# A change to a kernel

A Trainium2 kernel in Tile. Each change is traced through the code before it is run; then its result is given, and at the end why.

## The inputs

From the reference program:

~~~python
kernel_name = 'mk_adaln_d1_jaxref_r8_563a82'
_drawn_inputs = setup_inputs
def setup_inputs(seed: int=0):
    np.random.seed(seed)
    _w = jnp.asarray
    def _L0_attn_setup():
        import jax, jax.numpy as jnp
        import numpy as np
        D_HEAD = 64
        MASK_FILL = -1000000.0
        key = jax.random.key(seed)
        ks = jax.random.split(key, 5)
        batch, seq, d_model, n_heads, d_head = (4, 256, 128, 16, D_HEAD)
        bound_qkv = float(np.sqrt(6.0 / (d_model + n_heads * d_head)))
        bound_out = float(np.sqrt(6.0 / (d_head + n_heads * d_model)))
        return {'resid': jax.random.normal(ks[0], (batch, seq, d_model), dtype=jnp.float32), 'W_Q': jax.random.uniform(ks[1], (d_model, n_heads, d_head), jnp.float32, -bound_qkv, bound_qkv), 'W_K': jax.random.uniform(ks[2], (d_model, n_heads, d_head), jnp.float32, -bound_qkv, bound_qkv), 'W_V': jax.random.uniform(ks[3], (d_model, n_heads, d_head), jnp.float32, -bound_qkv, bound_qkv), 'W_out': jax.random.uniform(ks[4], (d_head, n_heads, d_model), jnp.float32, -bound_out, bound_out), 'b_out': jnp.zeros((d_model,), dtype=jnp.float32)}
    _L0_attn_in = _L0_attn_setup()
    def _L0_ffn_setup():
        import jax, jax.numpy as jnp
        import numpy as np
        from jax import lax
        D = 128
        H = 512
        E = 8
        TOPK = 2
        key = jax.random.key(seed)
        ks = jax.random.split(key, 7)
        s = 0.02
        return {'x': jax.random.normal(ks[0], (2, 256, D), dtype=jnp.float32), 'W1': jax.random.normal(ks[1], (E, D, H), dtype=jnp.float32) * s, 'b1': jnp.zeros((E, H), dtype=jnp.float32), 'W2': jax.random.normal(ks[2], (E, H, D), dtype=jnp.float32) * s, 'b2': jnp.zeros((E, D), dtype=jnp.float32), 'Wr': jax.random.normal(ks[3], (D, E), dtype=jnp.float32) * s, 'br': jnp.zeros((E,), dtype=jnp.float32)}
    _L0_ffn_in = _L0_ffn_setup()
    _L0_c = _w((lambda *s: np.random.randn(*s).astype(np.float32) * 0.05)(16, 128))
    _L0_wmod = _w((lambda *s: np.random.randn(*s).astype(np.float32) * 0.05)(128, 6 * 128) * 128 ** (-0.5))
    _d = {'L0_attn_resid': _L0_attn_in['resid'], 'L0_attn_W_Q': _L0_attn_in['W_Q'], 'L0_attn_W_K': _L0_attn_in['W_K'], 'L0_attn_W_V': _L0_attn_in['W_V'], 'L0_attn_W_out': _L0_attn_in['W_out'], 'L0_attn_b_out': _L0_attn_in['b_out'], 'L0_ffn_W1': _L0_ffn_in['W1'], 'L0_ffn_b1': _L0_ffn_in['b1'], 'L0_ffn_W2': _L0_ffn_in['W2'], 'L0_ffn_b2': _L0_ffn_in['b2'], 'L0_ffn_Wr': _L0_ffn_in['Wr'], 'L0_ffn_br': _L0_ffn_in['br'], 'L0_c': _L0_c, 'L0_wmod': _L0_wmod}
    _x0 = _d['L0_attn_resid']
    _d['L0_attn_resid'] = jax.random.normal(jax.random.fold_in(jax.random.key(seed), 1), (16, 512, 128), dtype=_x0.dtype)
    del _x0
    return _d
def setup_inputs(seed=0):
    import zlib
    import numpy as np
    out = dict(_drawn_inputs(seed))
    spreads = {'L0_attn_b_out': (0.0, 0.338),
     'L0_ffn_b1': (0.0, 0.8),
     'L0_ffn_b2': (0.0, 0.487),
     'L0_ffn_br': (0.0, 0.46)}
    factors = {'L0_attn_W_Q': 8.0,
     'L0_attn_W_K': 8.0,
     'L0_attn_W_V': 4.134,
     'L0_attn_W_out': 4.081,
     'L0_ffn_W1': 5.97,
     'L0_ffn_W2': 5.39,
     'L0_ffn_Wr': 3.655}
    for name, (base, spread) in spreads.items():
        noise = np.random.default_rng([zlib.crc32(name.encode()), seed]).standard_normal(out[name].shape)
        drawn = base * np.exp(spread * noise) if base else spread * noise
        out[name] = jnp.asarray(drawn.astype(out[name].dtype))
    for name, factor in factors.items():
        out[name] = (out[name] * factor).astype(out[name].dtype)
    return out
~~~

## The kernel

This version passes the check below. Parts that the changes do not touch are left out, as marked.

~~~python
from contextlib import ExitStack
import concourse.bass as bass
import concourse.tile as tile
from concourse import mybir
from concourse._compat import with_exitstack
from concourse.bass import ts
from concourse.masks import make_causal_mask, make_identity
FP = mybir.dt.float32
I32 = mybir.dt.int32
AF = mybir.ActivationFunctionType
ALU = mybir.AluOpType
AX = mybir.AxisListType
P = 128
EPS = 1e-5
MASKED = -1e30
@with_exitstack
def kernel_body(
    ctx: ExitStack,
    tc: tile.TileContext,
    resid: bass.AP,
    w_q: bass.AP,
    w_k: bass.AP,
# ... lines 23 to 34 left out
):
    nc = tc.nc
    B, S, D = resid.shape
    NH, DH = w_q.shape[1:]
    E, _, HID = w1.shape
    assert D == P and 2 * DH == P and S == 512 and NH == 16 and E == 8
    NT = S // P
    NP = NH // 2
    VH = 2 if NH * DH > 512 else 1
    VW = NH * DH // VH
    NHC = HID // P
    LAST = B - 1
    TT = 256
    C = TT // P
    NO_ROW = 1 << 24
    LATE, EARLY = B - 2, 48
    def tiles_after(elements):
        return 2 * elements * S // TT + E - 1
    assert 2 * LATE * S // TT >= EARLY
    NST = tiles_after(LATE) + tiles_after(B - LATE)
    RUN = 2 * B * S // TT + E // 2
    FRESH = S // TT
    ROWW = HID + NHC * D + D + NHC
    QSCALE = 1.0 / float(DH) ** 0.5
    const = ctx.enter_context(tc.tile_pool(name="const", bufs=1))
    work = ctx.enter_context(tc.tile_pool(name="work", bufs=2))
    small = ctx.enter_context(tc.tile_pool(name="small", bufs=3))
    ring = ctx.enter_context(tc.tile_pool(name="ring", bufs=4, space=bass.MemoryType.PSUM))
    def banks(name):
        return ring.tile([P, 2, 512], FP, tag="ring", name=name)
    def bank(name):
        return banks(name)[:, 0, :]
    rt = ctx.enter_context(tc.tile_pool(name="rt", bufs=1))
    dram = ctx.enter_context(tc.tile_pool(name="dram", bufs=1, space=bass.MemoryType.DRAM))
    ET = mybir.EngineType
    in_order = tc.manual_schedule(engines={ET.PE, ET.DVE, ET.Activation, ET.SP})
    in_order.__enter__()
    class Pinned:
        last, free = None, []
        def behind(self, ins, others):
            for other in others:
                tc.add_manual_dep(
                    ins,
                    other.name,
                    mybir.DependencyInfo(mybir.DependencyClass.NoSync, mybir.DependencyReason.DATA),
                    reason="program order",
                )
        def call(self, name, free, *args, **kw):
            made = getattr(nc.gpsimd, name)(*args, **kw)
            self.behind(made.ins, [self.last] if self.last else [])
            if free:
                self.free.append(made.ins)
            else:
                self.behind(made.ins, self.free)
                self.last, self.free = made.ins, []
            return made
        def __getattr__(self, name):
            return lambda *args, **kw: self.call(name, False, *args, **kw)
    gpsimd = Pinned()
    c_sb = const.tile([B, D], FP, name="c_sb")
    nc.sync.dma_start(out=c_sb, in_=c)
    x_tiles = {}
    def load_x(b):
        x = work.tile([P, NT, D], FP, tag="x", name=f"x_{b}", bufs=3)
        nc.sync.dma_start(out=x, in_=resid[b].rearrange("(t p) d -> p t d", p=P))
        x_tiles[b] = x
    load_x(0)
    wmod_sb = work.tile([P, 6, D], FP, tag="pT", name="wmod_sb")
    nc.scalar.dma_start(out=wmod_sb, in_=wmod.rearrange("k (j d) -> k j d", d=D))
    wq_sb = const.tile([P, NH * DH], FP, name="wq_sb")
    nc.sync.dma_start(out=wq_sb, in_=w_q.rearrange("d h k -> d (h k)"))
    wk_sb = const.tile([P, NH * DH], FP, name="wk_sb")
    nc.scalar.dma_start(out=wk_sb, in_=w_k.rearrange("d h k -> d (h k)"))
    wv_sb = const.tile([P, NH * DH], FP, name="wv_sb")
    nc.sync.dma_start(out=wv_sb, in_=w_v.rearrange("d h k -> d (h k)"))
    load_x(1)
    later = []
    def fill(a, value):
        later.append(lambda: gpsimd.memset(a, value))
    ident = const.tile([P, P], FP, name="ident")
    make_identity(nc, ident)
    half = const.tile([P, NT], FP, name="half")
    nc.gpsimd.memset(half, -0.5)
    mask = const.tile([P, S], FP, name="mask")
    nc.gpsimd.memset(mask, 0.0)
    make_causal_mask(nc, mask[:, S - P : S], MASKED)
    wo_sb = const.tile([P, NP, D], FP, name="wo_sb")
    bo_sb = const.tile([P, D], FP, name="bo_sb")
    br_sb = const.tile([P, E], FP, name="br_sb")
    wr_sb = const.tile([P, E], FP, name="wr_sb")
    b1_sb = const.tile([E * NHC, P], FP, name="b1_sb")
    def load_rest():
        wo_pairs = w_out.rearrange("c (n j) d -> j c n d", j=2)
        nc.sync.dma_start(out=b1_sb, in_=b1.rearrange("e (k p) -> (e k) p", p=P))
        for j in range(2):
            nc.sync.dma_start(out=wo_sb[j * DH : (j + 1) * DH], in_=wo_pairs[j])
        nc.sync.dma_start(out=bo_sb, in_=b_out.partition_broadcast(P))
        nc.sync.dma_start(out=br_sb, in_=b_r.partition_broadcast(P))
        nc.sync.dma_start(out=wr_sb, in_=w_r)
    sg = const.tile([B, D], FP, name="sg")
    nc.scalar.activation(sg, c_sb, AF.Exp, scale=-1.0)
    nc.vector.tensor_scalar_add(sg, sg, 1.0)
    nc.vector.reciprocal(sg, sg)
    nc.vector.tensor_mul(sg, sg, c_sb)
    ps = bank("ps_scT")
    nc.tensor.transpose(ps[:, :B], sg, ident[:B, :B])
    scT = const.tile([P, B], FP, name="scT")
    nc.vector.tensor_copy(scT, ps[:, :B])
    modT = const.tile([P, 2, B], FP, name="modT")
    def modulation():
        ps = bank("ps_mod")
        for k, j in enumerate((0, 1)):
            nc.tensor.matmul(ps[:, k * B : (k + 1) * B], wmod_sb[:, j, :], scT, start=True, stop=True)
        nc.vector.tensor_copy(modT.rearrange("p k b -> p (k b)"), ps[:, : 2 * B])
        nc.vector.tensor_scalar_add(modT[:, 1, :], modT[:, 1, :], 1.0)
    MODS = 4 * D
    mods_rows = dram.tile([B, MODS], FP, name="mods_rows")
    first_banks = {}
    def modulation_matmuls():
        ps = first_banks["mods"] = bank("ps_mods")
        for k, j in enumerate((2, 5, 3, 4)):
            nc.tensor.matmul(ps[:B, k * D : (k + 1) * D], scT, wmod_sb[:, j, :], start=True, stop=True)
    def modulation_rows():
        ps = first_banks.pop("mods")
        rows = work.tile([B, MODS], FP, tag="o", name="mods", bufs=1)
        size = work.tile([B, 2 * D], FP, tag="xn", name="gate_size")
        nc.vector.tensor_copy(rows, ps[:B])
        g = rows[:, : 2 * D]
        nc.vector.scalar_tensor_tensor(size, g, -1.0, g, ALU.mult, ALU.max)
        nc.vector.tensor_scalar_max(size, size, 0.25)
        nc.vector.tensor_scalar(g, g, 0.0, 2.0, ALU.is_ge, ALU.mult)
        nc.vector.scalar_tensor_tensor(g, g, -1.0, size, ALU.add, ALU.mult)
        nc.vector.tensor_scalar_add(rows[:, 3 * D :], rows[:, 3 * D :], 1.0)
        nc.sync.dma_start(out=mods_rows, in_=rows)
    mods = {}
    def load_mods(b):
        mods[b] = small.tile([P, MODS], FP, tag="mods", name=f"mods_{b}", bufs=2)
        nc.sync.dma_start(out=mods[b], in_=mods_rows[b].partition_broadcast(P))
    gates_b = {}
    def load_gate_b(b):
        gates_b[b] = small.tile([P, D], FP, tag="gate", name=f"gb_{b}", bufs=4)
        nc.sync.dma_start(out=gates_b[b], in_=mods_rows[b, D : 2 * D].partition_broadcast(P))
    b1T = const.tile([P, E * NHC], FP, name="b1T")
    def transposed_b1():
        ps = first_banks["b1"] = bank("ps_b1")
        nc.tensor.transpose(ps[:, : E * NHC], b1_sb, ident[: E * NHC, : E * NHC])
    def copied_b1():
        nc.vector.tensor_copy(b1T, first_banks.pop("b1")[:, : E * NHC])
    wall = dram.tile([E * P, ROWW], FP, name="wall")
    empty = const.tile([P, C, D + 1], FP, name="empty")
    fill(empty, 0.0)
    fill(empty.bitcast(I32)[:, :, D : D + 1], NO_ROW)
    hs = dram.tile([NST * TT, D + 1], FP, name="hs")
    ys = dram.tile([2 * B * S, D], FP, name="ys")
# ... lines 189 to 211 left out
    after = const.tile([P, P], FP, name="after")
    ones = const.tile([P, P], FP, name="ones")
    tile_rows = const.tile([P, FRESH], FP, name="tile_rows")
    tile_of = const.tile([P, 1], FP, name="tile_of")
    def numbers():
        gpsimd.affine_select(
            out=after, in_=after, pattern=[[-1, P]], base=0, channel_multiplier=1,
            compare_op=ALU.is_ge, fill=1.0,
        )
        gpsimd.iota(tile_rows, pattern=[[TT, FRESH]], base=0, channel_multiplier=0,
                    allow_small_or_imprecise_dtypes=True)
        gpsimd.iota(tile_of, pattern=[[0, 1]], base=0, channel_multiplier=1,
                    allow_small_or_imprecise_dtypes=True)
# ... lines 225 to 227 left out
    over_e = const.tile([P, NT, E], FP, name="over_e")
    fill(over_e, 1.0)
    fill(over_e[:, :, 0:1], 0.0)
    over_t = const.tile([P, E, NT + 1], FP, name="over_t")
# ... lines 232 to 234 left out
    evictions = []
    def layernorm(b, which, half_of):
        x = x_tiles[b]
        n = f"{b}_{which}"
        if half_of == 0:
            mv = small.tile([P, NT, nc.vector.BN_AGGR_DIM], FP, tag="mv", name=f"mv_{n}", bufs=2)
            rstd = small.tile([P, NT], FP, tag="rstd", name=f"rstd_{n}", bufs=2)
            xn = work.tile([P, NT, D], FP, tag="xn", name=f"xn_{n}")
            xn_tiles[b, which] = (xn, mv, rstd)
        xn, mv, rstd = xn_tiles[b, which]
        st = small.tile([P, 2, nc.vector.BN_STATS_DIM], FP, tag="st", name=f"st_{n}_{half_of}", bufs=2)
# ... lines 246 to 251 left out
    def deviation(b, which):
        _, _, rstd = xn_tiles[b, which]
        gpsimd.tensor_tensor(rstd, rstd, half, ALU.pow)
    def normalise(b, which, half_of):
        xn, mv, rstd = xn_tiles[b, which]
        for t in range(2 * half_of, 2 * half_of + 2):
            nc.vector.tensor_scalar(
                xn[:, t, :], x_tiles[b][:, t, :], mv[:, t, 0:1], rstd[:, t : t + 1], ALU.subtract, ALU.mult
            )
    H = P // 2
    def turned(name, rows):
        ps = banks(name)[:, :, : S // 2].rearrange("p h (t q) -> p t h q", q=H)
        for t in range(NT):
            for h in range(2):
                r = slice(h * H, (h + 1) * H)
                nc.tensor.transpose(ps[:, t, h, :], rows[r, t, :], ident[r, r])
        return ps
    def in_halves(hT):
        return hT.rearrange("p (t h q) -> p t h q", h=2, q=H)
    h2 = {}
    h2_rows = {b: dram.tile([S, D], FP, name=f"h2_rows_{b}") for b in range(B)}
    x_rows = {b: dram.tile([S, D], FP, name=f"x_rows_{b}") for b in range(B)}
    def in_rows(a):
        return a.rearrange("(t p) d -> p t d", p=P)
    def kept(a):
        return a.rearrange("(p t) d -> p t d", p=P)
    offs = {}
    def offset(b):
        _, mv, rstd = xn_tiles[b, 1]
        offs[b] = small.tile([P, NT], FP, tag="off", name=f"off_{b}", bufs=2)
        nc.vector.scalar_tensor_tensor(offs[b], mv[:, :, 0], -1.0, rstd, ALU.mult, ALU.mult)
    def second_norm(b):
        x = x_tiles[b]
        xn, _, rstd = xn_tiles.pop((b, 1))
        row = mods[b][:, 2 * D :]
        off = offs.pop(b)
        for t in range(NT):
            gpsimd.tensor_scalar(
                xn[:, t, :], x[:, t, :], rstd[:, t : t + 1], off[:, t : t + 1], ALU.mult, ALU.add
            )
        full = [P, NT, D]
        gpsimd.tensor_tensor(xn, xn, row[:, D:].unsqueeze(1).to_broadcast(full), ALU.mult)
        gpsimd.tensor_tensor(xn, xn, row[:, :D].unsqueeze(1).to_broadcast(full), ALU.add)
        h2[b] = xn
    def store(b):
        nc.sync.dma_start(out=kept(x_rows[b]), in_=x_tiles[b])
        nc.sync.dma_start(out=kept(h2_rows[b]), in_=h2[b])
    hT1 = {}
    v_tiles = {}
    qk_tiles = {}
    zT_tiles = {}
    pT_tiles = {}
    p_tiles = {}
    def project_qk(b, n):
        ps = banks(f"ps_qk_{b}_{n}")
        nc.tensor.matmul(ps[:, 0, :], wq_sb[:, ts(n, P)], hT1[b], start=True, stop=True)
        nc.tensor.matmul(ps[:, 1, :], wk_sb[:, ts(n, P)], hT1[b], start=True, stop=True)
        qk = work.tile([P, 2, S], FP, tag="qk", name=f"qk_{b}_{n}")
        qk_tiles[b, n] = qk
        evictions.append(lambda: nc.scalar.copy(qk, ps))
    def project_v(b, vh, half_of):
        if half_of == 0:
            v_tiles[b, vh] = work.tile([P, NT, VW], FP, tag="v", name=f"v_{b}_{vh}")
        v = v_tiles[b, vh]
        ps = banks(f"ps_v_{b}_{vh}_{half_of}")
        for k in range(2):
            t = 2 * half_of + k
            nc.tensor.matmul(ps[:, k, :], hT1[b][:, ts(t, P)], wv_sb[:, ts(vh, VW)], start=True, stop=True)
        evictions.append(lambda: nc.scalar.copy(v[:, 2 * half_of : 2 * half_of + 2, :], ps))
    def evict():
        while evictions:
            evictions.pop(0)()
    def scores(b, n, tiles):
        qk = qk_tiles[b, n]
        ps = banks(f"sc_{b}_{n}_{tiles[0]}")
        width = sum((i + 1) * P for i in tiles)
        p = work.tile([P, 2, width], FP, tag=f"p_{tiles[0]}", name=f"p_{b}_{n}_{tiles[0]}")
        off = 0
        for i in tiles:
            w = (i + 1) * P
            for j in range(2):
                r = slice(j * DH, (j + 1) * DH)
                nc.tensor.matmul(
                    ps[:, j, off : off + w], qk[r, 0, ts(i, P)], qk[r, 1, :w], start=True, stop=True
                )
            p_tiles[b, n, i] = (ps, p, slice(off, off + w))
            off += w
    stats = {}
    def masked_max(b, n, i):
        ps, p, r = p_tiles[b, n, i]
        nmax, den, rden = (
            small.tile([P, 2], FP, tag=f"{what}_{i}", name=f"{what}_{b}_{n}_{i}") for what in ("nmax", "den", "rden")
        )
        stats[b, n, i] = nmax, den, rden
        for j in range(2):
            masked = nc.vector.tensor_tensor_reduce(
# ... lines 348 to 351 left out
                scalar=-MASKED,
                op0=ALU.add,
                op1=ALU.min,
                accum_out=nmax[:, j : j + 1],
            )
        return masked.ins
    def exps(b, n, i):
        _, p, r = p_tiles[b, n, i]
        nmax, den, _ = stats[b, n, i]
        for j in range(2):
            nc.scalar.activation(
                p[:, j, r], p[:, j, r], AF.Exp, bias=nmax[:, j : j + 1], scale=-1.0, accum_out=den[:, j : j + 1]
            )
    def divide(b, n, i):
        _, p, r = p_tiles[b, n, i]
        _, den, rden = stats.pop((b, n, i))
        nc.vector.reciprocal(rden, den)
        for j in range(2):
            gpsimd.tensor_scalar(p[:, j, r], p[:, j, r], rden[:, j : j + 1], 1.0, ALU.mult, ALU.mult)
    def transposes(b, n, tiles):
        if tiles[0] == NT - 1:
            pT_tiles[b, n] = work.tile([P, NT, 2, S], FP, tag="pT", name=f"pT_{b}_{n}")
        pT = pT_tiles[b, n].rearrange("p t j s -> p (t j) s")
        ps = banks(f"ps_pT_{b}_{n}_{tiles[0]}").rearrange("p h (k q) -> p h k q", q=H)
        copies = []
        off = 0
        for i in tiles:
            _, p, r = p_tiles.pop((b, n, i))
            at = r.start
            for t in range(i + 1):
                for j in range(2):
                    for h in range(2):
                        rows = slice(h * H, (h + 1) * H)
                        nc.tensor.transpose(
                            ps[:, h, off + 2 * t + j, :],
                            p[rows, j, at + t * P : at + (t + 1) * P],
                            ident[rows, rows],
                        )
            copies.append((i, off))
            off += 2 * (i + 1)
        def copy(engine_copy):
            for i, off in copies:
                engine_copy(
                    pT[:, : 2 * (i + 1), ts(i, P)].rearrange("p k (h q) -> p k h q", h=2),
                    ps[:, :, off : off + 2 * (i + 1), :].rearrange("p h k q -> p k h q"),
                )
        return copy
    def z(b, n, ps=None):
# ... lines 400 to 403 left out
        for t in reversed(range(NT)):
            for own in (True, False)[: NT - t]:
                cols = slice(t * P, (t + 1) * P) if own else slice((t + 1) * P, S)
                for j in range(2):
                    nc.tensor.matmul(
                        ps[j * DH : (j + 1) * DH, cols],
                        v[:, t, col + j * DH : col + (j + 1) * DH],
                        pT[:, t, j, cols],
                        start=(t == NT - 1),
                        stop=(t == 0 and not own),
                    )
        zT = work.tile([P, S], FP, tag="zT", name=f"zT_{b}_{n}", bufs=NP + 2)
        zT_tiles[b, n] = zT
        return lambda: nc.scalar.copy(zT, ps)
    def attend(cur, prev, nxt, beside=None):
        beside = beside or {}
        def do(what):
            for task in beside.get(what, ()):
                task()
        if cur:
            scores(*cur, (3,))
            scores(*cur, (2,))
            scores(*cur, (1, 0))
            masked = masked_max(*cur, 3)
            exps(*cur, 3)
            masked_max(*cur, 2)
            exps(*cur, 2)
        if prev:
            z_copy = z(*prev)
        if nxt:
            project_qk(*nxt)
        for scatter in beside.get("quiet", ()):
            scatter(masked)
        if cur:
            divide(*cur, 3)
            for i in (1, 0):
                masked_max(*cur, i)
                exps(*cur, i)
            divide(*cur, 2)
        if prev:
            z_copy()
        do("a")
        if cur:
            divide(*cur, 1)
        do("b")
        if cur:
            divide(*cur, 0)
        do("units")
        evict()
        do("c")
        if cur:
            for tiles in ((3,), (2,)):
                transposes(*cur, tiles)(nc.vector.tensor_copy)
            transposes(*cur, (1, 0))(nc.scalar.copy)
        do("late")
        do("last")
    hT2 = {}
    attn_out = {}
    def project_out(b, half_of):
        ps = bank(f"ps_o_{b}_{half_of}")
        attn_out[b, half_of] = ps
        for t in range(2 * half_of, 2 * half_of + 2):
            for n in range(NP):
                nc.tensor.matmul(
                    ps[:, ts(t % 2, D)],
                    zT_tiles[b, n][:, ts(t, P)],
                    wo_sb[:, n, :],
                    start=(n == 0),
                    stop=(n == NP - 1),
                )
    def projected(b, half_of):
        if half_of == 0:
            attn_sum[b] = work.tile([P, NT, D], FP, tag="o", name=f"o_{b}", bufs=1)
        ps = attn_out.pop((b, half_of))
        nc.vector.tensor_tensor(
            attn_sum[b][:, 2 * half_of : 2 * half_of + 2, :],
            ps[:, : 2 * D].rearrange("p (t d) -> p t d", d=D),
            bo_sb.unsqueeze(1).to_broadcast([P, 2, D]),
            ALU.add,
        )
    def last_out(pairs):
        if "last" not in attn_out:
            attn_out["last"] = banks("ps_o_last")
        for n in pairs:
            for t in range(NT):
                nc.tensor.matmul(
                    attn_out["last"][:, 0, ts(t, D)],
                    zT_tiles[LAST, n][:, ts(t, P)],
                    wo_sb[:, n, :],
                    start=(n == 0 and t == 0),
                    stop=(n == NP - 1 and t == NT - 1),
                )
    def last_projected():
        attn_sum[LAST] = work.tile([P, NT, D], FP, tag="o", name=f"o_{LAST}", bufs=1)
        nc.vector.tensor_tensor(
            attn_sum[LAST],
            attn_out.pop("last")[:, 0, :].rearrange("p (t d) -> p t d", d=D),
            bo_sb.unsqueeze(1).to_broadcast([P, NT, D]),
            ALU.add,
        )
    attn_sum = {}
    def attended(b, half_of):
        x = x_tiles[b][:, 2 * half_of : 2 * half_of + 2, :]
        o = attn_sum[b][:, 2 * half_of : 2 * half_of + 2, :]
        gpsimd.tensor_tensor(o, o, mods[b][:, :D].unsqueeze(1).to_broadcast([P, 2, D]), ALU.mult)
        gpsimd.tensor_tensor(x, x, o, ALU.add)
    logit_banks = {}
    def logits(b):
        ps = bank(f"ps_r_{b}")
        for t in range(NT):
            nc.tensor.matmul(ps[:, ts(t, E)], hT2[b][:, ts(t, P)], wr_sb, start=True, stop=True)
        logit_banks[b] = ps
    more = const.tile([P, B * NT, E], FP, name="more")
    weight = const.tile([P, 2, B * NT], FP, name="weight")
    chosen_by = {}
    def weights(b):
        ps = logit_banks.pop(b)
        lg = small.tile([P, NT, E], FP, tag="lg", name=f"lg_{b}", bufs=2)
        top = small.tile([P, NT, 8], FP, tag="top", name=f"top_{b}", bufs=2)
        wt, sel = (small.tile([P, NT, E], FP, tag=what, name=f"{what}_{b}", bufs=2) for what in ("wt", "sel"))
        chosen_by[b] = wt, sel
        full = [P, NT, E]
        ps3 = ps[:, : NT * E].rearrange("p (t e) -> p t e", e=E)
        nc.vector.tensor_tensor(lg, ps3, br_sb.unsqueeze(1).to_broadcast(full), ALU.add)
        for t in range(NT):
            nc.vector.max(top[:, t, :], lg[:, t, :])
        nc.vector.tensor_tensor(wt, lg, top[:, :, 0:1].to_broadcast(full), ALU.subtract)
        nc.vector.tensor_tensor(sel, lg, top[:, :, 1:2].to_broadcast(full), ALU.is_ge)
        nc.scalar.activation(wt, wt, AF.Exp)
    def share(b):
        wt, sel = chosen_by[b]
        den = small.tile([P, NT], FP, tag="rd", name=f"rd_{b}", bufs=2)
        nc.vector.tensor_mul(wt, wt, sel)
        nc.vector.tensor_reduce(den, wt, AX.X, ALU.add)
        nc.vector.reciprocal(den, den)
        nc.vector.tensor_tensor(wt, wt, den.unsqueeze(2).to_broadcast([P, NT, E]), ALU.mult)
    def first_hT(b):
        hT1[b] = work.tile([P, S], FP, tag="hT1", name=f"hT1_{b}")
        xn, _, _ = xn_tiles.pop((b, 0))
        ps = turned(f"ps_hT_{b}", xn)
        evictions.append(
            lambda: nc.scalar.activation(
                in_halves(hT1[b]), ps, AF.Identity, bias=modT[:, 0, b : b + 1], scale=modT[:, 1, b : b + 1]
            )
        )
    def second_hT(b):
        hT2[b] = work.tile([P, S], FP, tag="hT2", name=f"hT2_{b}", bufs=1)
        ps = turned(f"ps_hT2_{b}", h2[b])
        evictions.append(lambda: nc.scalar.copy(in_halves(hT2[b]), ps))
    def in_parts(b, **parts):
        return {name: (lambda f=f, a=a: f(b, *a)) for name, (f, *a) in parts.items()}
    def starting(b):
        return in_parts(
            b,
            ln0=(layernorm, 0, 0),
            ln1=(layernorm, 0, 1),
            dev=(deviation, 0),
            norm0=(normalise, 0, 0),
            norm1=(normalise, 0, 1),
            hT=(first_hT,),
            v0=(project_v, 0, 0),
            v1=(project_v, 0, 1),
        )
    def finishing(b):
        return in_parts(
            b,
            mods=(load_mods,),
            o0=(project_out, 0),
            o1=(project_out, 1),
            add0=(projected, 0),
            add1=(projected, 1),
            x0=(attended, 0),
            x1=(attended, 1),
            ln0=(layernorm, 1, 0),
            ln1=(layernorm, 1, 1),
            dev=(deviation, 1),
            off=(offset,),
            norm=(second_norm,),
            store=(store,),
            hT=(second_hT,),
            lg=(logits,),
            wt=(weights,),
            share=(share,),
        )
    class Routed:
        def __init__(self):
            def state(name, shape):
                t = rt.tile(shape, FP, tag=name, name=name)
                fill(t, 0.0)
                return t
            self.room = state("rooms", [P, E])
            self.at = state("at", [P, E])
            self.ends = state("ends", [P, 1 + B * E])
            self.step = state("step", [P, B, E])
            fill(self.step, 1.0)
            fill(self.step[:, :, E - 1 :], 1.0 - E)
    G = Routed()
    two = rt.tile([P, E, NT + 1], FP, tag="two", name="two")
    fill(two, 0.0)
    slots_of = {}
    scattered = {False: [], True: []}
    loaded_early = []
    rows_of = {}
    def route(b):
        at = slice(b * NT, (b + 1) * NT)
        full, both = [P, NT, E], [P, 2, NT, E]
        tiles = {}
        def tmp(name, shape, dtype=FP, bufs=1):
            tiles[name] = rt.tile(shape, dtype, tag=name, name=f"{name}_{b}", bufs=bufs)
            return tiles[name]
        def choose():
# ... lines 615 to 617 left out
            nc.vector.tensor_tensor_scan(
                nth.rearrange(flat), over_e.rearrange(flat), sel.rearrange(flat), 0.0, ALU.mult, ALU.add
            )
            chosen = tmp("chosen", both, bufs=2)
            for r in range(2):
                nc.vector.scalar_tensor_tensor(chosen[:, r], nth, 1.0 + r, sel, ALU.is_equal, ALU.mult)
            nc.vector.tensor_tensor(
                two[:, :, 1:].rearrange("p e t -> p t e"), chosen[:, 0], chosen[:, 1], ALU.add
            )
            upto = tmp("upto", [P, E, NT + 1])
            flat = "p e t -> p (e t)"
            nc.vector.tensor_tensor_scan(
                upto.rearrange(flat), over_t.rearrange(flat), two.rearrange(flat), 0.0, ALU.mult, ALU.add
            )
            nc.vector.scalar_tensor_tensor(more[:, at, :], nth, 2.0, wt, ALU.is_gt, ALU.mult)
        def count():
            ps = tiles["ps"] = bank(f"ps_count_{b}")[:, : E * (NT + 1)]
            nc.tensor.matmul(ps, ones, tiles["upto"].rearrange("p e t -> p (e t)"), start=True, stop=False)
            nc.tensor.matmul(
                ps.rearrange("p (e t) -> p e t", e=E)[:, :, :NT], after, two[:, :, 1:], start=False, stop=True
            )
        def rank():
            pos = tmp("upto", [P, E, NT + 1])
            nc.vector.tensor_copy(pos.rearrange("p e t -> p (e t)"), tiles["ps"])
            tiles["pos"] = pos[:, :, :NT].rearrange("p e t -> p t e")
            tiles["now"] = pos[:, :, NT]
        def extend():
            if b == LATE:
                nc.vector.scalar_tensor_tensor(G.room, G.at, float(EARLY * TT), G.room, ALU.is_ge, ALU.mult)
            lack = tmp("lack", [P, E])
            nc.vector.tensor_tensor(lack, tiles["now"], G.room, ALU.subtract)
# ... lines 649 to 656 left out
            new = tmp("new", [P, E])
            nc.vector.tensor_reduce(new, need, AX.X, ALU.add)
            nc.vector.tensor_tensor_scan(
                G.ends[:, 1 + b * E : 1 + (b + 1) * E],
                ones[:, :E],
                new,
                G.ends[:, b * E : b * E + 1],
                ALU.mult,
                ALU.add,
            )
            to_new = tmp("to_new", [P, E])
            nc.vector.scalar_tensor_tensor(
                to_new, G.ends[:, b * E : (b + 1) * E], float(TT), G.room, ALU.mult, ALU.subtract
            )
            back = tmp("back", [P, E])
            nc.vector.tensor_tensor(back, G.at, to_new, ALU.subtract)
        def place():
            pos = tiles["pos"]
            room = tmp("room", full)
            nc.vector.tensor_tensor(room, pos, G.room.unsqueeze(1).to_broadcast(full), ALU.is_lt)
            nc.vector.tensor_tensor(room, room, tiles["back"].unsqueeze(1).to_broadcast(full), ALU.mult)
            nc.vector.tensor_tensor(pos, pos, tiles["to_new"].unsqueeze(1).to_broadcast(full), ALU.add)
            nc.vector.tensor_tensor(pos, pos, room, ALU.add)
        def pick():
            wt, _ = chosen_by.pop(b)
            chosen = tiles["chosen"]
            part = tmp("part", both)
            pos = tiles["pos"]
            nc.vector.tensor_tensor(part, chosen, pos.unsqueeze(1).to_broadcast(both), ALU.mult)
            where = tmp("where", [P, 2, NT])
            nc.vector.tensor_reduce(where, part, AX.X, ALU.add)
            slots_of[b] = tmp("slot", [P, 2, NT], I32, bufs=2)
            nc.vector.tensor_copy(slots_of[b], where)
            nc.vector.tensor_tensor(part, chosen, wt.unsqueeze(1).to_broadcast(both), ALU.mult)
            nc.vector.tensor_reduce(weight[:, :, at], part, AX.X, ALU.add)
        def carry_on():
            new = tiles["new"]
            kept_on = tmp("kept_on", [P, E])
            nc.vector.scalar_tensor_tensor(kept_on, new, 0.0, tiles["back"], ALU.is_equal, ALU.mult)
            nc.vector.tensor_tensor(G.at, tiles["to_new"], tiles["now"], ALU.add)
            nc.vector.tensor_tensor(G.at, G.at, kept_on, ALU.add)
            nc.vector.scalar_tensor_tensor(G.room, new, float(TT), tiles["lack"], ALU.mult, ALU.subtract)
        def experts():
# ... lines 700 to 715 left out
            in_dram = dram.tile([end - first, 1], I32, name=f"row_of_{first}")
            nc.sync.dma_start(out=in_dram, in_=row_of[first:end])
            rows_of[first] = rt.tile([1, end - first], I32, tag=f"rows_of_{first}", name=f"rows_of_{first}")
# ... lines 719 to 725 left out
    def scattering(b):
        rows = [work.tile([P, NT, D + 1], FP, tag="rows", name=f"rows_{b}_{r}") for r in range(2)]
# ... lines 728 to 755 left out
    def behind_all(ins, others, reason):
        for other in others:
            tc.add_manual_dep(
                ins,
                other.name,
                mybir.DependencyInfo(mybir.DependencyClass.Sync, mybir.DependencyReason.DATA),
                reason=reason,
            )
    blocks = {}
    WB = 3
    AHEAD = 2 * WB
    def weight_load(k, fresh=False):
        if fresh or k < AHEAD and k % WB == 0:
            blocks[k % AHEAD // WB] = work.tile([P, WB, ROWW], FP, tag="pT", name=f"wexp_{k}")
        first = 0 if k < EARLY else EARLY
        row = nc.values_load(
            rows_of[first][0:1, k - first : k - first + 1],
            engines=(ET.SP,),
            min_val=0,
            max_val=(E - 1) * P,
            skip_runtime_bounds_check_because="the expert's number is clamped",
        )
        nc.sync.dma_start(out=slot_weights(k), in_=wall[bass.ds(row, P), :])
    def slot_weights(k):
        return blocks[k % AHEAD // WB][:, k % WB, :]
    row_blocks = {}
    def slot_load(k):
        row_blocks[k] = work.tile([P, 2, C, D + 1], FP, tag=("p_2", "p_1")[k // 2 % 2], name=f"hrow_{k}")
# ... lines 784 to 795 left out
    def slot_rows(k):
        h = row_blocks[k // 2 * 2][:, k % 2]
        ps = bank(f"ps_hs_{k}")
        for c in range(C):
            nc.tensor.transpose(ps[:, ts(c, P)], h[:, c, :D], ident)
        hT = work.tile([P, TT], FP, tag="hT1", name=f"hsT_{k}")
        nc.vector.tensor_copy(hT, ps[:, :TT])
        to_rows[k] = small.tile([P, C], I32, tag="to_rows", name=f"to_rows_{k}", bufs=16)
        nc.vector.tensor_copy(to_rows[k], h.bitcast(I32)[:, :, D])
        return hT
    def slot_hidden(k, hT):
        n = TT
        wts = slot_weights(k)
        hid = work.tile([P, NHC, n], FP, tag="p_3", name=f"hid_{k}")
        ps = banks(f"ps_h_{k}")
# ... lines 811 to 819 left out
    YB = 4
    def slot_out(k, hid):
        wts = slot_weights(k)
        ps = bank(f"ps_e_{k}")
# ... lines 824 to 832 left out
        if k % YB == 0:
            y_blocks[k // YB] = work.tile([P, YB, C, D], FP, tag="qk", name=f"yrow_{k // YB}")
# ... lines 835 to 862 left out
        hT = {0: slot_rows(0)}
# ... lines 864 to 879 left out
    def fetch(b, all_sent=False):
        got = work.tile([P, 2, NT, D], FP, tag="v", name=f"got_{b}")
        rows = ys[2 * b * S : 2 * (b + 1) * S, :].rearrange("(r p t) d -> p r t d", r=2, p=P)
# ... lines 883 to 896 left out
    def fetch_x(b):
        x2[b] = work.tile([P, NT, D], FP, tag="zT", name=f"x2_{b}", bufs=NP + 2)
        nc.sync.dma_start(out=x2[b], in_=kept(x_rows[b]))
        load_gate_b(b)
    def combine(b, width=NT):
        x, got = x2.pop(b), got_tiles.pop(b)
        gb = gates_b.pop(b)
        y = work.tile([P, NT, D], FP, tag="zT", name=f"y_{b}", bufs=NP + 2)
# ... lines 905 to 925 left out
    def put(b):
        nc.sync.dma_start(out=in_rows(out[b]), in_=results.pop(b))
    dense_blocks = []
    def dense_block():
        e = 3 * len(dense_blocks)
        m = min(3, E - e)
        if m <= 0:
            return
        wts = work.tile([P, 3, ROWW], FP, tag="pT", name=f"dense_w_{e}_{len(blocks)}")
        for j in range(m):
            nc.sync.dma_start(out=wts[:, j, :], in_=wall[(e + j) * P : (e + j + 1) * P, :])
        dense_blocks.append(wts)
    def dense_hidden(e, wts, hT):
        halves = []
        for k in range(0, NHC, 2):
            hid = work.tile([P, 2, S], FP, tag=("qk", "p_3")[k // 2], name=f"dense_hid_{e}_{k}")
            halves.append(hid)
            ps = banks(f"ps_dh_{e}_{k}")
            for j in range(2):
                nc.tensor.matmul(ps[:, j, :], wts[:, ts(k + j, P)], hT, start=True, stop=True)
            for j in range(2):
                at = ROWW - NHC + k + j
                nc.scalar.activation(hid[:, j, :], ps[:, j, :], AF.Gelu, bias=wts[:, at : at + 1])
        return halves
    def dense_out(e, wts, hid, wt, y):
        ps = bank(f"ps_de_{e}")
# ... lines 952 to 960 left out
        o = work.tile([P, NT, D], FP, tag="xn", name=f"dense_o_{e}")
# ... lines 962 to 968 left out
        for t in range(NT):
            nc.vector.scalar_tensor_tensor(
                y[:, t, :], o[:, t, :], wt[:, t, e : e + 1], y[:, t, :], ALU.mult, ALU.add
            )
    def dense(b, hT, x, wt):
        load_gate_b(b)
        gb = gates_b.pop(b)
        y = work.tile([P, NT, D], FP, tag="o", name=f"dense_y_{b}", bufs=1)
        nc.vector.memset(y, 0.0)
# ... lines 978 to 980 left out
        for e in range(E + 1):
            if e < E:
                hid[e] = dense_hidden(e, dense_blocks[e // 3][:, e % 3, :], hT)
            if e > 0:
                dense_out(e - 1, dense_blocks[(e - 1) // 3][:, (e - 1) % 3, :], hid.pop(e - 1), wt, y)
            if e and e % 3 == 0:
                dense_block()
            yield
        dense_blocks.clear()
        nc.vector.tensor_tensor(y, y, gb.unsqueeze(1).to_broadcast([P, NT, D]), ALU.mult)
        nc.vector.tensor_tensor(y, y, x, ALU.add)
        nc.sync.dma_start(out=in_rows(out[b]), in_=y)
    def dense_rest(b):
        h = work.tile([P, NT, D], FP, tag="hT1", name=f"rest_h_{b}")
        nc.sync.dma_start(out=h, in_=kept(h2_rows[b]))
        x = work.tile([P, NT, D], FP, tag="x", name=f"rest_x_{b}", bufs=3)
        load = nc.sync.dma_start(out=x, in_=in_rows(out[b]))
        behind_all(load.ins, stored.get(b, ()), "the element's output so far")
        hT = work.tile([P, S], FP, tag="hT2", name=f"rest_hT_{b}", bufs=1)
        ps = bank(f"ps_rest_{b}")
        for t in range(NT):
            nc.tensor.transpose(ps[:, ts(t, P)], h[:, t, :], ident)
        nc.scalar.copy(hT, ps)
        for _ in dense(b, hT, x, more[:, b * NT : (b + 1) * NT, :]):
            pass
    routes = {}
    scatters = []
    def scatter(parts, behind=None):
        try:
            parts.send(behind)
        except StopIteration:
            pass
    begin = starting(0)
    for name in ("ln0", "ln1"):
        begin[name]()
    modulation()
    for name in ("dev", "norm0", "norm1", "hT"):
        begin[name]()
        evict()
    project_qk(0, 0)
    evict()
    for task in later:
        task()
    pairs = [(b, n) for b in range(B) for n in range(NP)]
    BESIDE = {
        0: dict(a="r.share", b="r.choose", quiet="1", units="f.o0 r.count", c="1 s.ln0 f.add0 r.rank",
                last="f.x0"),
        1: dict(quiet="1", units="f.o1", c="1 s.ln1 r.extend r.place f.add1", last="s.dev f.x1"),
        2: dict(b="s.norm0", quiet="1", units="v0", c="s.norm1 r.pick", last="rows"),
        3: dict(units="s.hT", c="f.ln0"),
        4: dict(quiet="1", units="v1", c="f.ln1 r.carry", last="f.dev"),
        5: dict(a="f.off", quiet="1", units="s.v0", c="f.norm"),
        6: dict(quiet="1", units="s.v1 f.hT", last="f.store"),
        7: dict(units="f.lg", c="f.wt", last="m.mods"),
    }
    BESIDE_LAST = {
        0: dict(a="r.share", b="r.choose", quiet="1", units="f.o0 r.count", c="1 f.add0 r.rank", last="f.x0"),
        1: dict(quiet="1", units="f.o1", c="1 r.extend r.place f.add1", last="f.x1"),
        2: dict(quiet="1", units="v0", c="r.pick", last="rows"),
        3: dict(quiet="1", units="v1", c="1 f.ln0 r.carry", last="r.experts"),
        4: dict(quiet="1", c="1 f.ln1", last="f.dev"),
        5: dict(a="f.off", quiet="1", c="1 f.norm"),
        6: dict(quiet="1", units="f.hT", c="1", last="f.store"),
        7: dict(units="f.lg o01234", c="f.wt", late="o56", last="m.mods"),
    }
    FIRST = {
        0: dict(units=[begin["v0"], begin["v1"], modulation_matmuls], c=[modulation_rows], last=[load_rest]),
        1: dict(units=[transposed_b1], c=[copied_b1], last=[lay_out]),
    }
    ends = finishing(LAST)
    for at, (b, n) in enumerate(pairs):
        prev = pairs[at - 1] if at else None
        nxt = pairs[at + 1] if at + 1 < len(pairs) else None
# ... lines 1054 to 1064 left out
        for where, words in (BESIDE if b < LAST else BESIDE_LAST)[n].items():
            for word in words.split():
                if word in ("v0", "v1"):
                    tasks = [lambda b=b, k=int(word[1]): project_v(b, 1, k)]
                elif word == "rows":
                    tasks = [lambda of=b - 2: scatters.append(scattering(of)) or next(scatters[-1])] * (b > 1)
                elif word[0] == "o":
                    tasks = [lambda ns=word[1:]: last_out([int(n) for n in ns])]
                elif word == "1":
                    tasks = [lambda behind=None: scatter(scatters[-1], behind)] * bool(scatters)
                else:
                    of, name = word.split(".")
# ... lines 1077 to 1079 left out
    some = const.tile([P, 2], I32, name="some")
    is_left = {}
    def left_here():
        is_left[0] = small.tile([P, 3], FP, tag="left", name="left", bufs=1)
        here = is_left[0][:, 0:1]
        nc.vector.tensor_reduce(here, more.rearrange("p t e -> p (t e)"), AX.X, ALU.max)
        nc.vector.tensor_scalar(here, here, 0.0, None, ALU.is_gt)
        for k, (elements, tiles) in enumerate(((B - 1, tiles_after(B - 1)), (B, RUN))):
            end = G.ends[:, elements * E : elements * E + 1]
            nc.vector.scalar_tensor_tensor(here, end, float(tiles), here, ALU.is_gt, ALU.max)
    def left_all():
        ps = bank("ps_left")
        nc.tensor.matmul(ps[:, 0:1], ones, is_left[0][:, 0:1], start=True, stop=True)
        nc.vector.tensor_copy(some[:, 0:1], ps[:, 0:1])
    for k in (0, 2):
# ... lines 1095 to 1101 left out
    tiles = slots()
# ... lines 1103 to 1150 left out
    def left_tiles():
        for k in range(RUN, NST):
            if k % 2 == 0:
                slot_load(k)
            weight_load(k, True)
            slot_out(k, slot_hidden(k, slot_rows(k)))
            slot_send(k)
        for b in range(LATE, B):
            fetch_x(b)
            fetch(b, True)
            combine(b, 2)
    with tc.If(nc.values_load(some[0:1, 0:1], min_val=0, max_val=P) > 0):
        gpsimd.last, gpsimd.free = None, []
# ... lines 1164 to 1166 left out
_INS = [
# ... lines 1168 to 1182 left out
_OUTS = [((16, 512, 128), "float32")]
def kernel(**inputs):
# ... lines 1185 to 1191 left out
    for name in _INS:
        a = _np.ascontiguousarray(inputs[name])
        arrays[f"in_{name}_dram"] = a
        args.append(nc.dram_tensor(f"in_{name}_dram", a.shape, _mybir.dt.from_np(a.dtype), kind="ExternalInput").ap())
    for i, (shape, dtype) in enumerate(_OUTS):
        dt = _mybir.dt.from_np(_np.dtype(dtype))
        args.append(nc.dram_tensor(f"out_{i}_dram", shape, dt, kind="ExternalOutput").ap())
# ... lines 1199 to 1204 left out
~~~

## The check

Each version is built for the chip and then run in the instruction-level simulator with its race detector on. The run must end, and the outputs must be finite and agree with the reference within bounds. A version can fail by a data race, a semaphore race, a deadlock, NaN or inf, wrong values, a read of memory that it has not written, or a refusal by the build. The simulator fills memory that was never written with NaN and refuses most reads of bytes that still belong to an earlier tile. Tile gives a tile its slot at its first write; tiles of one tag take their slots in the order in which the code first writes them, while other ready work may be reordered; a deadlock over slots is found when the kernel is built. The race detector takes semaphore waits and drains, with what follows from them, as order. Queue order serves between TensorE's matmuls and transposes, except in the row-tile case below; on another engine it does not order a compute instruction's write after an earlier compute instruction's read, whatever the distance. It also counts as data races, when nothing orders them, two engines on one PSUM bank and 32-partition quadrant, reads included; two matmuls from different row tiles of one tiling mode into one bank and quadrant; and two Pool instructions in which different Q7 cores both read or both write the same 16 partitions, the cores being counted from each operand's start partition. A wait on an engine's compute instruction covers its earlier compute instructions. Most reads of SBUF or PSUM bytes last written under another tensor's name are refused, padding included.

## Change 1, to the kernel above

~~~diff
--- before.py
+++ after.py
@@ -92,7 +92,7 @@
             return lambda *args, **kw: self.call(name, False, *args, **kw)
     gpsimd = Pinned()
     c_sb = const.tile([B, D], FP, name="c_sb")
-    nc.sync.dma_start(out=c_sb, in_=c)
+    nc.scalar.dma_start(out=c_sb, in_=c)
     x_tiles = {}
     def load_x(b):
         x = work.tile([P, NT, D], FP, tag="x", name=f"x_{b}", bufs=3)
@@ -104,7 +104,6 @@
     wq_sb = const.tile([P, NH * DH], FP, name="wq_sb")
     nc.sync.dma_start(out=wq_sb, in_=w_q.rearrange("d h k -> d (h k)"))
     wk_sb = const.tile([P, NH * DH], FP, name="wk_sb")
-    nc.scalar.dma_start(out=wk_sb, in_=w_k.rearrange("d h k -> d (h k)"))
     wv_sb = const.tile([P, NH * DH], FP, name="wv_sb")
     nc.sync.dma_start(out=wv_sb, in_=w_v.rearrange("d h k -> d (h k)"))
     load_x(1)
@@ -133,13 +132,20 @@
         nc.sync.dma_start(out=wr_sb, in_=w_r)
     sg = const.tile([B, D], FP, name="sg")
     nc.scalar.activation(sg, c_sb, AF.Exp, scale=-1.0)
-    nc.vector.tensor_scalar_add(sg, sg, 1.0)
-    nc.vector.reciprocal(sg, sg)
-    nc.vector.tensor_mul(sg, sg, c_sb)
-    ps = bank("ps_scT")
-    nc.tensor.transpose(ps[:, :B], sg, ident[:B, :B])
+    nc.scalar.dma_start(out=wk_sb, in_=w_k.rearrange("d h k -> d (h k)"))
     scT = const.tile([P, B], FP, name="scT")
-    nc.vector.tensor_copy(scT, ps[:, :B])
+    first_banks = {"warm": bank("ps_warm")}
+    def warm_up(n):
+        for _ in range(n):
+            nc.tensor.matmul(first_banks["warm"][:, :P], ident, ident, start=True, stop=True)
+    def silu():
+        nc.vector.tensor_scalar_add(sg, sg, 1.0)
+        nc.vector.reciprocal(sg, sg)
+        nc.vector.tensor_mul(sg, sg, c_sb)
+        ps = first_banks["scT"] = bank("ps_scT")
+        nc.tensor.transpose(ps[:, :B], sg, ident[:B, :B])
+    def copied_scT():
+        nc.vector.tensor_copy(scT, first_banks.pop("scT")[:, :B])
     modT = const.tile([P, 2, B], FP, name="modT")
     def modulation():
         ps = bank("ps_mod")
@@ -149,7 +155,6 @@
         nc.vector.tensor_scalar_add(modT[:, 1, :], modT[:, 1, :], 1.0)
     MODS = 4 * D
     mods_rows = dram.tile([B, MODS], FP, name="mods_rows")
-    first_banks = {}
     def modulation_matmuls():
         ps = first_banks["mods"] = bank("ps_mods")
         for k, j in enumerate((2, 5, 3, 4)):
@@ -158,14 +163,18 @@
         ps = first_banks.pop("mods")
         rows = work.tile([B, MODS], FP, tag="o", name="mods", bufs=1)
         size = work.tile([B, 2 * D], FP, tag="xn", name="gate_size")
-        nc.vector.tensor_copy(rows, ps[:B])
-        g = rows[:, : 2 * D]
-        nc.vector.scalar_tensor_tensor(size, g, -1.0, g, ALU.mult, ALU.max)
-        nc.vector.tensor_scalar_max(size, size, 0.25)
-        nc.vector.tensor_scalar(g, g, 0.0, 2.0, ALU.is_ge, ALU.mult)
-        nc.vector.scalar_tensor_tensor(g, g, -1.0, size, ALU.add, ALU.mult)
-        nc.vector.tensor_scalar_add(rows[:, 3 * D :], rows[:, 3 * D :], 1.0)
-        nc.sync.dma_start(out=mods_rows, in_=rows)
+        nc.scalar.copy(rows, ps[:B])
+        def arithmetic():
+            g = rows[:, : 2 * D]
+            gpsimd.tensor_scalar(size, g, -1.0, 1.0, ALU.mult, ALU.mult)
+            gpsimd.tensor_tensor(size, size, g, ALU.max)
+            gpsimd.tensor_scalar(size, size, 0.25, 1.0, ALU.max, ALU.mult)
+            gpsimd.tensor_scalar(g, g, 0.0, 2.0, ALU.is_ge, ALU.mult)
+            gpsimd.tensor_scalar(g, g, -1.0, 1.0, ALU.add, ALU.mult)
+            gpsimd.tensor_tensor(g, g, size, ALU.mult)
+            gpsimd.tensor_scalar(rows[:, 3 * D :], rows[:, 3 * D :], 1.0, 1.0, ALU.add, ALU.mult)
+            nc.sync.dma_start(out=mods_rows, in_=rows)
+        later.append(arithmetic)
     mods = {}
     def load_mods(b):
         mods[b] = small.tile([P, MODS], FP, tag="mods", name=f"mods_{b}", bufs=2)
@@ -309,6 +318,12 @@
         qk = work.tile([P, 2, S], FP, tag="qk", name=f"qk_{b}_{n}")
         qk_tiles[b, n] = qk
         evictions.append(lambda: nc.scalar.copy(qk, ps))
+    def first_qk():
+        qk = qk_tiles[0, 0] = work.tile([P, 2, S], FP, tag="qk", name="qk_0_0")
+        for k, w in enumerate((wq_sb, wk_sb)):
+            ps = bank(f"ps_qk_0_0_{k}")
+            nc.tensor.matmul(ps, w[:, :P], hT1[0], start=True, stop=True)
+            evictions.append(lambda k=k, ps=ps: nc.scalar.copy(qk[:, k], ps))
     def project_v(b, vh, half_of):
         if half_of == 0:
             v_tiles[b, vh] = work.tile([P, NT, VW], FP, tag="v", name=f"v_{b}_{vh}")
@@ -1011,13 +1026,19 @@
         except StopIteration:
             pass
     begin = starting(0)
-    for name in ("ln0", "ln1"):
+    warm_up(12)
+    for name in ("ln0", "ln1", "dev"):
         begin[name]()
+    silu()
+    warm_up(5)
+    begin["norm0"]()
+    copied_scT()
+    begin["norm1"]()
     modulation()
-    for name in ("dev", "norm0", "norm1", "hT"):
-        begin[name]()
-        evict()
-    project_qk(0, 0)
+    begin["hT"]()
+    warm_up(4)
+    evict()
+    first_qk()
     evict()
     for task in later:
         task()
@@ -1044,7 +1065,11 @@
         7: dict(units="f.lg o01234", c="f.wt", late="o56", last="m.mods"),
     }
     FIRST = {
-        0: dict(units=[begin["v0"], begin["v1"], modulation_matmuls], c=[modulation_rows], last=[load_rest]),
+        0: dict(
+            units=[begin["v0"], begin["v1"], modulation_matmuls],
+            c=[modulation_rows],
+            last=[lambda: later.pop()(), load_rest],
+        ),
         1: dict(units=[transposed_b1], c=[copied_b1], last=[lay_out]),
     }
     ends = finishing(LAST)
~~~

### Trace

1. Hunks in order.
   - `c_sb` load moves from the SP queue to the ACT queue.
   - `wk_sb` load moves after the `Exp` on the ACT queue.
   - The inline silu becomes `silu()` and `copied_scT()`. A `ps_warm` bank and `warm_up(n)` are added (tag `ring`), and `first_banks` is created earlier.
   - `modulation_rows` copies with ACT. Its arithmetic moves to Pool in a closure put on `later` (tags `o`, `xn`).
   - `first_qk` replaces `project_qk(0, 0)`: two `ring` tiles, one `qk` tile.
   - The opening is reordered with 12, 5 and 4 warm matmuls.
   - `FIRST[0]` gains `lambda: later.pop()()` before `load_rest`.

2. ACT queue at the start. The order is `c_sb` DMA, `wmod_sb` DMA, `nc.scalar.activation(sg, c_sb, AF.Exp, scale=-1.0)`, `wk_sb` DMA. The Exp waits on the `c_sb` completion. Does `wk_sb` have a reader before its write? Its first reader is `first_qk`, traced much later, so Tile records a read after the DMA. The DMA needs nothing from PE. The Trainium skill (DMA page) says only the full completion semaphore means the data has landed, and Tile waits on that. Closed.

3. Names. `first_banks` is built once, as `{"warm": bank("ps_warm")}`, and the old `first_banks = {}` is removed, so the entry is not lost. `silu` sets "scT" and `copied_scT` pops it; `"mods"` and `"b1"` work as before. `later` and `gpsimd` exist before any closure using them runs.

4. Ring slots: 4 slots of two banks, 8 banks in all. By first write: `ps_warm` slot 0, `ps_scT` slot 1, `ps_mod` slot 2, `ps_hT_0` slot 3. Does the late `warm_up(4)`, traced after `begin["hT"]()`, still own its slot? All four tiles fit at once, so nothing has to displace it. `ps_qk_0_0_0` is the fifth tile; scT's slot is freed by `copied_scT`, mod's by its DVE copy, and warm's by the last warm matmul, all traced earlier. `ps_qk_0_0_1` takes another. Scores (3), (2) and (1, 0) then need slots released by mod or warm, by the hT eviction, and by the first qk copy. Both evictions are emitted by `evict()` before `attend`, so ACT reaches them before any `exps`. `project_qk` for pair 1 waits for the second qk copy, also earlier. No cycle.

5. PE order: 12 warm, scT transpose, 5 warm, two `ps_mod` matmuls, 16 half transposes, 4 warm, two qk matmuls. Each warm matmul writes `[:, :P]`, 512 bytes per partition in one bank, from `ident`, a full 128-row operand. Can two warm writes race? They are TensorE instructions of one full-height tile; the Trainium skill's PSUM page says matmuls start and complete in program order. If a qk matmul inherits the bank, it is again a full 128-row matmul behind them. `start=True` each time, so no old bits count. No engine reads the warm bank. `ident` comes from Pool through `make_identity` before, and Tile orders the read.

6. Row tiles. `turned` puts h=0 in bank 0 and h=1 in bank 1 of its own slot; the scT transpose has 16 rows in its own bank and DVE reads it before release. Reuse of these banks passes through DVE or ACT readers. No two row tiles meet in one bank at once.

7. DVE order: layernorm halves, three silu ops, norm0, scT copy, norm1, mod copy and add. Does a wait run backwards? norm0 needs `rstd` from Pool's `pow`, whose inputs are the layernorm results and `half`, both earlier. The scT copy needs the transpose, which needs silu; the mod copy needs PE's matmuls, which need scT. Every edge points back in program order. Lines 246 to 251 of layernorm are left out, and the change does not alter them. The hT eviction reads `modT` after the add. It is also emitted before `first_qk` reads `hT1[0]`, because `evict()` stands between.

8. `first_qk` shapes: `w[:, :P]` is 128x128, `hT1[0]` 128x512, output one bank of 512 fp32. `qk[:, k]` is [128, 512], and the lambda binds `k` and `ps`. Both halves are written: q to index 0, k to index 1, as `scores` reads. For pair n=0, `ts(0, P)` equals `:P`. The values agree with `project_qk`.

9. `modulation_rows` in pair 0 "c": ACT copies `ps[:B]` [16, 512] into `rows` [16, 512]. The bank is released by that copy before the three transposes need slots; ACT meets it ahead of its own transpose copy. ACT reads PSUM; Pool touches only `rows` and `size`, both SBUF, so the rule against Pool and PSUM is kept.

10. Does `later.pop()()` take the right closure? The loop over `later` does not clear it, so the fills stay, but `arithmetic` is appended in "c" and popped in "last" of the same `attend`. No printed fill call falls between. Lines 1054 to 1064, which merge `FIRST`, are left out; the printed order in `attend` is "c" then "last".

11. Values. For g=-0.1: size = 0.1, max with g is 0.1, then 0.25; g becomes 0, then -1, then -0.25. The old form: (0-1)*0.25 = -0.25. For g=0.4: size 0.4, g 2, 1, 0.4. The last slice gains 1. Identical.

12. Pool ordering. Does a write of `g` overtake `tensor_tensor(size, size, g, ALU.max)`? The following `tensor_scalar(size, size, 0.25, ...)` depends on that max through `size`, and Tile also records the write after read on `g`. All operands start at partition 0 and span 16, so only core 0 is involved. The Trainium skill says consecutive Pool instructions are not a barrier between different cores; here none differ. The operations are plain fp32 elementwise with immediates; the Trainium skill does not list any Pool refusal of `max` or `is_ge`, so a small doubt stays.

13. Tags. `xn` has two slots: `xn_0_0`, then `size`, then `xn_1_0` first written at pair 2's norm0. `size` is now first written in "last" of pair 0, still before that. `rows` in `o` (one slot) ends with its DMA; the next `o` writer is `projected(0, 0)` in pair 8.

14. SP: the `mods_rows` store waits on Pool, then `load_rest` follows. `transposed_b1` in pair 1 waits for `b1_sb` behind it. Within pair 0, Pool's chain ahead of the arithmetic is the divides, whose producers are all in pair 0 and ahead of pair 1's PE work. No cycle. `load_mods(0)` comes at pair 7's "last", after the store, with the DRAM dependency tracked.

15. Forecast: no fault stands. The riskiest new access is the live warm bank beside three other ring tiles; four slots, and a last warm matmul traced before `first_qk` asks for a fifth, close it. The deferred `arithmetic` comes next, closed by its pop in the same pair, before any reader of `mods_rows`. A build refusal of a Pool operation is the main remainder.

Verdict before the run: it passes the check (chance of passing: 88 in 100).

### Result

The version was refused by the build.

~~~text
AssertionError: tensor_tensor on nc.gpsimd: max with in0 dt.float32, in1 dt.float32 and out dt.float32 has no Pool-engine datapath: with a floating-point out the Pool engine runs only pow, or add, subtract and mult on floating-point inputs (neuron-cc: NCC_IBIR766 "the Pool engine only supports pow/add/subtract/mult for float TensorTensor", or NCC_IXCG966 / NCC_IXCG083 when in0 is a 32- or 64-bit integer); use nc.vector.tensor_tensor
  line 1071, in <lambda>: last=[lambda: later.pop()(), load_rest],
  line 170, in arithmetic: gpsimd.tensor_tensor(size, size, g, ALU.max)
  line 92, in <lambda>: return lambda *args, **kw: self.call(name, False, *args, **kw)
  line 83, in call: made = getattr(nc.gpsimd, name)(*args, **kw)
~~~

## Trying a fix

The build refuses `gpsimd.tensor_tensor(size, size, g, ALU.max)` in `arithmetic`: both inputs and the output are float32, and for a float output the Pool `tensor_tensor` runs only pow, add, subtract and mult. The change set this off by splitting the Vector engine's `scalar_tensor_tensor(size, g, -1.0, g, ALU.mult, ALU.max)` into a Pool negation and a Pool maximum of two tensors. The negation before it was accepted. The call is reached through `later.pop()()`, so the closure and its place are sound. A repair can supply the magnitude of `g` with operations that Pool has. Moving the maximum back to the Vector engine would also serve, but would undo part of the move. The sign is computed anyway, and `g` times its sign is the magnitude, so computing the sign first keeps everything on Pool. No other printed Pool `tensor_tensor` uses a maximum.

~~~diff
--- before.py
+++ after.py
@@ -167,9 +167,8 @@
         def arithmetic():
             g = rows[:, : 2 * D]
-            gpsimd.tensor_scalar(size, g, -1.0, 1.0, ALU.mult, ALU.mult)
-            gpsimd.tensor_tensor(size, size, g, ALU.max)
-            gpsimd.tensor_scalar(size, size, 0.25, 1.0, ALU.max, ALU.mult)
-            gpsimd.tensor_scalar(g, g, 0.0, 2.0, ALU.is_ge, ALU.mult)
-            gpsimd.tensor_scalar(g, g, -1.0, 1.0, ALU.add, ALU.mult)
+            gpsimd.tensor_scalar(size, g, 0.0, 2.0, ALU.is_ge, ALU.mult)
+            gpsimd.tensor_scalar(size, size, -1.0, 1.0, ALU.add, ALU.mult)
+            gpsimd.tensor_tensor(g, g, size, ALU.mult)
+            gpsimd.tensor_scalar(g, g, 0.25, 1.0, ALU.max, ALU.mult)
             gpsimd.tensor_tensor(g, g, size, ALU.mult)
             gpsimd.tensor_scalar(rows[:, 3 * D :], rows[:, 3 * D :], 1.0, 1.0, ALU.add, ALU.mult)
~~~

`size` becomes plus or minus 1, `g` its magnitude, then at least 0.25, and the kept last product restores the sign: -0.1 gives -0.25 and 0.4 gives 0.4, as before. Both Pool `tensor_tensor` calls are now multiplications. There is one instruction fewer and no new tile. The main risk is that `tensor_scalar` with `is_ge` or `max`, not yet reached by the build, is refused too; a fault in the ring's order could also have been hidden. Chance of passing: 83 in 100.

The patched version passed the check.

The pass confirms the cause. The build accepts `is_ge` and `max` in a Pool `tensor_scalar` with immediates, so the doubt in the forecast falls away, and no fault in the ring's order showed. The patch cures the fault, for a product with the sign replaces the refused maximum and the gates keep their values. It gives up nothing of the move to Pool; no other printed place needs mending. The patched version was not run on a chip.

## Why change 1 failed

The rule that decides the case comes from the message: legality on Pool depends on the instruction form and the dtype, and a float `tensor_tensor` there has a short list of operations that leaves out the maximum. Before the change these lines were protected because the same maximum stood on VectorE as a `scalar_tensor_tensor`, a form and an engine outside that rule.

On a chip. The build refuses this version, so no program exists and nothing reaches a chip.

The trace in hindsight. Step 12 went wrong. It quoted `tensor_tensor(size, size, g, ALU.max)`, examined its ordering, and left the legality question as "a small doubt". That it had found no refusal served as permission, and `tensor_tensor` was not separated from `tensor_scalar`. Step 15 named a Pool refusal as the main remainder but still forecast a pass.

The printed code gave a warning: every printed Pool `tensor_tensor` on float tiles before the change uses `pow`, `mult` or `add`, while the printed two-tensor maximum stands on `nc.vector`. That is a hint, not the rule, which the message states.

Step 10 found no printed fill between the append in "c" and the pop in "last"; that holds, since `Routed` and `two` are built before `attend` runs. Step 11's arithmetic is right. Step 5 miscounts: it lists "16 half transposes", but `turned` makes 8, from `NT` = 4 tiles by two halves; no conclusion rests on that count. The pass of the patched version showed no second fault.

To carry over. When a change moves elementwise work from `nc.vector` to `nc.gpsimd`, check each operation by instruction form and dtype: a float `tensor_tensor` on Pool is limited to `pow`, `add`, `subtract` and `mult`, while the patched version builds `max` and `is_ge` in `tensor_scalar` with immediates.
